# Top-MLP tail moved from PE and ScalarE to VectorE, with the step order, the table and weight splits and the index load rescheduled

A Trainium2 kernel in raw Bass, reviewed for correctness before it was run.

## The reference

~~~python
import numpy as np
import jax
import jax.numpy as jnp
def _softmax(x, axis=-1):
    return jax.nn.softmax(x, axis=axis)
def _gelu(x):
    return jax.nn.gelu(x, approximate=True)
def _silu(x):
    return jax.nn.silu(x)
def _sigmoid(x):
    return jax.nn.sigmoid(x)
def _layernorm(x, axis=-1, eps=1e-05):
    m = jnp.mean(x, axis=axis, keepdims=True)
    v = jnp.var(x, axis=axis, keepdims=True)
    return (x - m) / jnp.sqrt(v + eps)
def _scatter_add(tgt, idx, src, axis=0):
    return tgt.at[idx].add(src)
def _segment_sum(src, seg, n):
    return jax.ops.segment_sum(src, seg, n)
kernel_name = 'mk_dlrm_tower_d1_rec_r8_24401c'
def setup_inputs(seed: int=0):
    np.random.seed(seed)
    _w = jnp.asarray
    def _rec_inputs():
        import jax
        import jax.numpy as jnp
        _tk = jax.random.key(seed)
        dense_ctx = jax.random.normal(jax.random.fold_in(_tk, 190), (2048, 16), jnp.float32)
        ids = jnp.stack([jax.random.randint(jax.random.fold_in(_tk, 200 + f), (2048,), 0, v, jnp.int32) for f, v in enumerate([1250, 1000, 1250, 1250, 1250, 1250, 125000, 12500, 1000, 1250, 12500, 1250, 1000, 1250, 12500, 12500, 12500, 1000, 1000, 1250, 1000, 1250, 1000, 1250, 1000, 1250, 1250])], axis=1)
        tbl_0 = 0.05 * jax.random.normal(jax.random.fold_in(_tk, 500 + 0), (1250, 128), jnp.float32)
        tbl_1 = 0.05 * jax.random.normal(jax.random.fold_in(_tk, 500 + 1), (1000, 128), jnp.float32)
        tbl_2 = 0.05 * jax.random.normal(jax.random.fold_in(_tk, 500 + 2), (1250, 128), jnp.float32)
        tbl_3 = 0.05 * jax.random.normal(jax.random.fold_in(_tk, 500 + 3), (1250, 128), jnp.float32)
        tbl_4 = 0.05 * jax.random.normal(jax.random.fold_in(_tk, 500 + 4), (1250, 128), jnp.float32)
        tbl_5 = 0.05 * jax.random.normal(jax.random.fold_in(_tk, 500 + 5), (1250, 128), jnp.float32)
        tbl_6 = 0.05 * jax.random.normal(jax.random.fold_in(_tk, 500 + 6), (125000, 128), jnp.float32)
        tbl_7 = 0.05 * jax.random.normal(jax.random.fold_in(_tk, 500 + 7), (12500, 128), jnp.float32)
        tbl_8 = 0.05 * jax.random.normal(jax.random.fold_in(_tk, 500 + 8), (1000, 128), jnp.float32)
        tbl_9 = 0.05 * jax.random.normal(jax.random.fold_in(_tk, 500 + 9), (1250, 128), jnp.float32)
        tbl_10 = 0.05 * jax.random.normal(jax.random.fold_in(_tk, 500 + 10), (12500, 128), jnp.float32)
        tbl_11 = 0.05 * jax.random.normal(jax.random.fold_in(_tk, 500 + 11), (1250, 128), jnp.float32)
        tbl_12 = 0.05 * jax.random.normal(jax.random.fold_in(_tk, 500 + 12), (1000, 128), jnp.float32)
        tbl_13 = 0.05 * jax.random.normal(jax.random.fold_in(_tk, 500 + 13), (1250, 128), jnp.float32)
        tbl_14 = 0.05 * jax.random.normal(jax.random.fold_in(_tk, 500 + 14), (12500, 128), jnp.float32)
        tbl_15 = 0.05 * jax.random.normal(jax.random.fold_in(_tk, 500 + 15), (12500, 128), jnp.float32)
        tbl_16 = 0.05 * jax.random.normal(jax.random.fold_in(_tk, 500 + 16), (12500, 128), jnp.float32)
        tbl_17 = 0.05 * jax.random.normal(jax.random.fold_in(_tk, 500 + 17), (1000, 128), jnp.float32)
        tbl_18 = 0.05 * jax.random.normal(jax.random.fold_in(_tk, 500 + 18), (1000, 128), jnp.float32)
        tbl_19 = 0.05 * jax.random.normal(jax.random.fold_in(_tk, 500 + 19), (1250, 128), jnp.float32)
        tbl_20 = 0.05 * jax.random.normal(jax.random.fold_in(_tk, 500 + 20), (1000, 128), jnp.float32)
        tbl_21 = 0.05 * jax.random.normal(jax.random.fold_in(_tk, 500 + 21), (1250, 128), jnp.float32)
        tbl_22 = 0.05 * jax.random.normal(jax.random.fold_in(_tk, 500 + 22), (1000, 128), jnp.float32)
        tbl_23 = 0.05 * jax.random.normal(jax.random.fold_in(_tk, 500 + 23), (1250, 128), jnp.float32)
        tbl_24 = 0.05 * jax.random.normal(jax.random.fold_in(_tk, 500 + 24), (1000, 128), jnp.float32)
        tbl_25 = 0.05 * jax.random.normal(jax.random.fold_in(_tk, 500 + 25), (1250, 128), jnp.float32)
        tbl_26 = 0.05 * jax.random.normal(jax.random.fold_in(_tk, 500 + 26), (1250, 128), jnp.float32)
        _rk = jax.random.fold_in(_tk, 7)
        W_top1 = 0.0521996 * jax.random.normal(jax.random.fold_in(_tk, 801), (367, 512), jnp.float32)
        W_top2 = 0.0441942 * jax.random.normal(jax.random.fold_in(_tk, 802), (512, 256), jnp.float32)
        W_top3 = 0.0625 * jax.random.normal(jax.random.fold_in(_tk, 803), (256, 1), jnp.float32)
        b_top1 = jnp.zeros((512,), jnp.float32)
        b_top2 = jnp.zeros((256,), jnp.float32)
        return (dense_ctx, ids, tbl_0, tbl_1, tbl_2, tbl_3, tbl_4, tbl_5, tbl_6, tbl_7, tbl_8, tbl_9, tbl_10, tbl_11, tbl_12, tbl_13, tbl_14, tbl_15, tbl_16, tbl_17, tbl_18, tbl_19, tbl_20, tbl_21, tbl_22, tbl_23, tbl_24, tbl_25, tbl_26, W_top1, b_top1, W_top2, b_top2, W_top3)
    dense_ctx, ids, tbl_0, tbl_1, tbl_2, tbl_3, tbl_4, tbl_5, tbl_6, tbl_7, tbl_8, tbl_9, tbl_10, tbl_11, tbl_12, tbl_13, tbl_14, tbl_15, tbl_16, tbl_17, tbl_18, tbl_19, tbl_20, tbl_21, tbl_22, tbl_23, tbl_24, tbl_25, tbl_26, W_top1, b_top1, W_top2, b_top2, W_top3 = _rec_inputs()
    def _L0_rec_setup():
        import jax, jax.numpy as jnp
        import numpy as np
        NUM_FEATURES = 27
        EMBED_DIM = 128
        BATCH = 4096
        key = jax.random.key(seed)
        inputs = jax.random.normal(key, (BATCH, NUM_FEATURES, EMBED_DIM), dtype=jnp.float32)
        return {'inputs': inputs}
    _L0_rec_all = _L0_rec_setup()
    _L0_rec_in = {k: v for k, v in _L0_rec_all.items() if k in ()}
    del _L0_rec_all
    return {'dense_ctx': dense_ctx, 'ids': ids, 'tbl_0': tbl_0, 'tbl_1': tbl_1, 'tbl_2': tbl_2, 'tbl_3': tbl_3, 'tbl_4': tbl_4, 'tbl_5': tbl_5, 'tbl_6': tbl_6, 'tbl_7': tbl_7, 'tbl_8': tbl_8, 'tbl_9': tbl_9, 'tbl_10': tbl_10, 'tbl_11': tbl_11, 'tbl_12': tbl_12, 'tbl_13': tbl_13, 'tbl_14': tbl_14, 'tbl_15': tbl_15, 'tbl_16': tbl_16, 'tbl_17': tbl_17, 'tbl_18': tbl_18, 'tbl_19': tbl_19, 'tbl_20': tbl_20, 'tbl_21': tbl_21, 'tbl_22': tbl_22, 'tbl_23': tbl_23, 'tbl_24': tbl_24, 'tbl_25': tbl_25, 'tbl_26': tbl_26, 'W_top1': W_top1, 'b_top1': b_top1, 'W_top2': W_top2, 'b_top2': b_top2, 'W_top3': W_top3}
def reference(dense_ctx, ids, tbl_0, tbl_1, tbl_2, tbl_3, tbl_4, tbl_5, tbl_6, tbl_7, tbl_8, tbl_9, tbl_10, tbl_11, tbl_12, tbl_13, tbl_14, tbl_15, tbl_16, tbl_17, tbl_18, tbl_19, tbl_20, tbl_21, tbl_22, tbl_23, tbl_24, tbl_25, tbl_26, W_top1, b_top1, W_top2, b_top2, W_top3):
    import jax
    import jax.numpy as jnp
    def _L0_rec_ref(inputs):
        import jax, jax.numpy as jnp
        import numpy as np
        NUM_FEATURES = 27
        EMBED_DIM = 128
        BATCH = 4096
        interactions = jnp.einsum('bnd,bmd->bnm', inputs, inputs)
        n = inputs.shape[1]
        i, j = jnp.triu_indices(n, k=1)
        return interactions[:, i, j]
    e = jnp.stack([tbl_0[ids[:, 0]], tbl_1[ids[:, 1]], tbl_2[ids[:, 2]], tbl_3[ids[:, 3]], tbl_4[ids[:, 4]], tbl_5[ids[:, 5]], tbl_6[ids[:, 6]], tbl_7[ids[:, 7]], tbl_8[ids[:, 8]], tbl_9[ids[:, 9]], tbl_10[ids[:, 10]], tbl_11[ids[:, 11]], tbl_12[ids[:, 12]], tbl_13[ids[:, 13]], tbl_14[ids[:, 14]], tbl_15[ids[:, 15]], tbl_16[ids[:, 16]], tbl_17[ids[:, 17]], tbl_18[ids[:, 18]], tbl_19[ids[:, 19]], tbl_20[ids[:, 20]], tbl_21[ids[:, 21]], tbl_22[ids[:, 22]], tbl_23[ids[:, 23]], tbl_24[ids[:, 24]], tbl_25[ids[:, 25]], tbl_26[ids[:, 26]]], axis=1)
    z = _L0_rec_ref(e)
    z = z.reshape(z.shape[0], -1)
    h = jnp.concatenate([z, dense_ctx], axis=1)
    h = jnp.maximum(h @ W_top1 + b_top1, 0.0)
    h = jnp.maximum(h @ W_top2 + b_top2, 0.0)
    y = h @ W_top3
    return y
_drawn_inputs = setup_inputs
def setup_inputs(seed=0):
    import zlib
    import numpy as np
    out = dict(_drawn_inputs(seed))
    spreads = {'b_top1': (0.0, 0.1), 'b_top2': (0.0, 0.1)}
    factors = {}
    for name, (base, spread) in spreads.items():
        noise = np.random.default_rng([zlib.crc32(name.encode()), seed]).standard_normal(out[name].shape)
        drawn = base * np.exp(spread * noise) if base else spread * noise
        out[name] = jnp.asarray(drawn.astype(out[name].dtype))
    for name, factor in factors.items():
        out[name] = (out[name] * factor).astype(out[name].dtype)
    return out
~~~

## The kernel before

This version passed the check below.

~~~python
from contextlib import ExitStack
import numpy as np
import concourse.bass as bass
from concourse import mybir
P = 128
FEATURES = 27
DIM = 128
BATCH = 2048
CTX = 16
HID1, HID2 = 512, 256
TILES = BATCH // P
GROUP = 2
GROUPS = TILES // GROUP
WIDE = GROUP * P
QUAD = 32
QUADS = P // QUAD
P_GRAM = (QUADS - 1) * QUAD + FEATURES
SLOT = 7
UNIT_SETS = 8
UNIT = UNIT_SETS * QUADS
UNITS = WIDE // UNIT
TILE_UNITS = UNITS // GROUP
SHARE_UNITS = 2
SHARES = UNITS // SHARE_UNITS
SMALL_ROWS = 1000
CHUNKS = 8
ROWS_P = SMALL_ROWS // CHUNKS
SMALL = 8
RAW = 5
LARGE = FEATURES - SMALL
TURNS = (LARGE + 3) // 4
SMALL_TURNS = (SMALL + 1) // 2
GROUP_TURNS = SMALL_TURNS + GROUP * TURNS
PER_BANK = GROUP_TURNS // 2
ONEHOTS = [(SMALL + 1) // 2, SMALL // 2]
CTX_AT = P - QUAD
def turn_slots(k):
    return min(4, LARGE - 4 * k)
STEPS = [("tile", 0, 0), ("tile", 0, 1), ("layer1", 0), ("small", 4), ("tile", 0, 2), ("layer1", 1),
         ("tile", 0, 3), ("small", 6), ("tile", 0, 4), ("layer1", 2), ("unit", 0), ("layer1", 3),
         ("tile", 1, 0), ("unit", 1), ("layer2", 0), ("tile", 1, 1), ("unit", 2), ("tile", 1, 2),
         ("tile", 1, 3), ("unit", 3), ("tile", 1, 4), ("layer2", 1), ("unit", 4), ("unit", 5),
         ("next small", 0), ("unit", 6), ("unit", 7), ("next small", 2), ("layer3",)]
ORDER = [("small", 0), ("small", 2)] + [step for step in STEPS if step[0] in ("small", "tile")]
WEIGHTS_AFTER = {0: [0, 1], 1: [2, 3], 2: range(4, RAW), TILE_UNITS: range(RAW, SLOT)}
def turn_tables(k):
    return range(k, min(k + 2, SMALL))
def small_turn(k):
    return ORDER.index(("small", k - k % 2))
def tile_turn(s, k):
    return ORDER.index(("tile", s, k))
def tower(nc, ids, ids_small, large_tables, small_tables, ctx_t, w1, w1_sides, b1, w2, b2, w3, out):
    fp32, fp32r, int32 = mybir.dt.float32, mybir.dt.float32r, mybir.dt.int32
    ACT = mybir.ActivationFunctionType
    ALU = mybir.AluOpType
    with ExitStack() as stack:
        def sb(name, shape, dt=fp32):
            return stack.enter_context(nc.sbuf_tensor(name, shape, dt))
        def sem(name):
            return stack.enter_context(nc.semaphore(name))
        ids_sb = sb("ids_sb", [P, TILES * LARGE], int32)
        ids_now = sb("ids_now", [P, GROUP, LARGE], int32)
        rows = sb("rows", [P, GROUP, LARGE, DIM])
        ctx_sb = sb("ctx_sb", [P, BATCH])
        ids_wide = sb("ids_wide", [P, SMALL, WIDE], int32)
        raw = sb("raw", [P, RAW, HID1])
        sides = sb("sides", [P, 2, SLOT])
        row_int = sb("row_int", [P, CHUNKS], int32)
        table_h = sb("table_h", [P, SMALL, CHUNKS, DIM], fp32r)
        table_l = sb("table_l", [P, SMALL, CHUNKS, DIM], fp32r)
        onehot = sb("onehot", [P, 2, CHUNKS, WIDE], fp32r)
        emb = sb("emb", [P, WIDE, QUAD])
        inter = sb("inter", [P, SLOT, WIDE])
        inter_h = sb("inter_h", [P, SLOT, WIDE], fp32r)
        inter_l = sb("inter_l", [P, SLOT, WIDE], fp32r)
        hid1 = sb("hid1", [P, HID1 // P, WIDE])
        hid2 = sb("hid2", [P, HID2 // P, WIDE])
        raw_table = emb[:, :, :].rearrange("p b f -> p (b f)").rearrange("p (n c) -> p n c", c=CHUNKS * DIM)
        w2_sb = sb("w2_sb", [P, HID1 // P, HID2])
        w1_sb = sb("w1_sb", [P, SLOT, HID1], fp32r)
        w3_sb = sb("w3_sb", [P, HID2 // P])
        b1_sb = sb("b1_sb", [P, HID1 // P])
        b2_sb = sb("b2_sb", [P, HID2 // P])
        ident = sb("ident", [P, P])
        zero = sb("zero", [P, 1])
        y_sb = sb("y_sb", [P, TILES])
        ps_t = [stack.enter_context(nc.psum_tensor(f"ps_t{i}", [P, 4 * P], fp32)) for i in range(2)]
        ps_g = [stack.enter_context(nc.psum_tensor(f"ps_g{i}", [P, UNIT_SETS, P], fp32)) for i in range(2)]
        ps_h = [stack.enter_context(nc.psum_tensor(f"ps_h{i}", [P, 2 * WIDE], fp32)) for i in range(2)]
        ids_in = sem("ids_in")
        ids_staged = sem("ids_staged")
        pool_passed = sem("pool_passed")
        ctx_sides_in = sem("ctx_sides_in")
        weights_in = sem("weights_in")
        table_in = [sem(f"table_in_{n}") for n in range(SMALL)]
        table_high = sem("table_high")
        table_split = sem("table_split")
        w1_in = [sem(f"w1_in_{j}") for j in range(SLOT)]
        w1_high = sem("w1_high")
        w1_split = sem("w1_split")
        const_zero = sem("const_zero")
        const_made = sem("const_made")
        pads_zero = sem("pads_zero")
        ids_wide_in = [sem(f"ids_wide_in_{i}") for i in range(SMALL_TURNS)]
        onehot_ready = [sem(f"onehot_ready_{i}") for i in range(2)]
        onehot_used = [sem(f"onehot_used_{i}") for i in range(2)]
        rows_in = [[sem(f"rows_in_{s}_{k}") for k in range(TURNS)] for s in range(GROUP)]
        transposed = sem("transposed")
        turn_out = [sem(f"turn_out_{i}") for i in range(2)]
        unit_done = sem("unit_done")
        unit_out_act = sem("unit_out_act")
        unit_out_dve = sem("unit_out_dve")
        inter_high = sem("inter_high")
        inter_low = sem("inter_low")
        layer1_done = sem("layer1_done")
        layer1_out = sem("layer1_out")
        layer2_done = sem("layer2_done")
        layer2_out = sem("layer2_out")
        layer3_done = sem("layer3_done")
        layer3_out = sem("layer3_out")
        out_stored = sem("out_stored")
        def copy_blocks(copy, u, which, done):
            for j in which:
                for q in range(QUADS):
                    n = min(SLOT, FEATURES - q * SLOT)
                    to = inter[QUAD * q:QUAD * q + FEATURES, 0:n, u * UNIT:(u + 1) * UNIT]
                    last = copy(to.rearrange("p m (c b) -> p b c m", b=QUADS)[:, j],
                                ps_g[u % 2][QUAD * j:QUAD * j + FEATURES, :,
                                            j * FEATURES + q * SLOT:j * FEATURES + q * SLOT + n])
            last.then_inc(done, 1)
        block = stack.enter_context(nc.Block())
        @block.sync
        def _(sp):
            def load_ids(k, g):
                tables = turn_tables(k)
                sp.dma_start(ids_wide[0:ROWS_P, k:tables[-1] + 1, :],
                             ids_small[k:tables[-1] + 1, bass.ds(g * WIDE, WIDE)].unsqueeze(0)
                             .to_broadcast([ROWS_P, len(tables), WIDE])).then_inc(ids_wide_in[k // 2], 16)
            def load_next_ids(g):
                for k in range(0, SMALL, 2):
                    end = turn_tables(k)[-1]
                    sp.wait_ge(onehot_ready[end % 2], (g - 1) * ONEHOTS[end % 2] + (k // 2 + 1))
                    load_ids(k, g)
            def load_w1(j):
                sp.dma_start(raw[:, j % RAW, :], w1[:, j, :]).then_inc(w1_in[j], 16)
            sp.dma_start(ids_sb[:, :], ids).then_inc(ids_in, 16)
            load_ids(0, 0)
            for n in range(SMALL):
                sp.dma_start(raw_table[0:ROWS_P, n, :], small_tables[n].rearrange("(p c) d -> p (c d)", c=CHUNKS)
                             ).then_inc(table_in[n], 16)
            for k in range(2, SMALL, 2):
                load_ids(k, 0)
            sp.dma_start(sides[:, :, :], w1_sides).then_inc(ctx_sides_in, 16)
            for copy in range(2):
                sp.dma_start(ctx_sb[CTX_AT + copy * CTX:CTX_AT + (copy + 1) * CTX, :], ctx_t
                             ).then_inc(ctx_sides_in, 16)
            sp.dma_start(w2_sb[:, :, :], w2).then_inc(weights_in, 16)
            sp.dma_start(b1_sb[:, :], b1).then_inc(weights_in, 16)
            sp.dma_start(b2_sb[:, :], b2).then_inc(weights_in, 16)
            sp.dma_start(w3_sb[:, :], w3).then_inc(weights_in, 16)
            for j in range(RAW):
                load_w1(j)
            load_next_ids(1)
            for j in range(RAW, SLOT):
                sp.wait_ge(w1_split, j + 1 - RAW)
                load_w1(j)
            with sp.Fori(2, GROUPS) as g:
                load_next_ids(g)
            sp.wait_ge(layer3_out, GROUPS + 1)
            sp.dma_start(out, y_sb[:, :]).then_inc(out_stored, 16)
            sp.wait_ge(out_stored, 16)
        @block.gpsimd
        def _(pool):
            def gather_tile(indices, s):
                for i in range(LARGE):
                    nc.gpsimd.indirect_dma_start(
                        rows[:, s, i, :], None, large_tables[i],
                        bass.IndirectOffsetOnAxis(ap=indices[:, i:i + 1], axis=0),
                    ).then_inc(rows_in[s][i // 4], 16)
            nc.gpsimd.memset(ident[:, :], 0.0).then_inc(const_zero, 1)
            nc.gpsimd.memset(zero[:, :], 0.0).then_inc(const_made, 1)
            pool.wait_ge(const_zero, 1)
            nc.gpsimd.affine_select(out=ident[:, :], in_=ident[:, :], compare_op=ALU.not_equal, fill=1.0,
                                    base=0, pattern=[[-1, P]], channel_multiplier=1).then_inc(const_made, 1)
            nc.gpsimd.iota(row_int[:, :], pattern=[[1, CHUNKS]], base=0,
                           channel_multiplier=CHUNKS).then_inc(const_made, 1)
            pool.wait_ge(ids_in, 16)
            for s in range(GROUP):
                gather_tile(ids_sb[:, s * LARGE:(s + 1) * LARGE], s)
            with pool.Fori(1, GROUPS) as g:
                for s in range(GROUP):
                    pool.wait_ge(ids_staged, (g - 1) * GROUP + (s + 1))
                    pool.sem_inc(pool_passed, 1)
                    gather_tile(ids_now[:, s, :], s)
        @block.tensor
        def _(pe):
            def look_up_small(k, g):
                turn = small_turn(k)
                pe.wait_ge(onehot_ready[k % 2], g * ONEHOTS[k % 2] + (k // 2 + 1))
                if k % 2 == 0:
                    pe.wait_ge(turn_out[turn % 2], g * PER_BANK + (turn // 2 + 1))
                to = ps_t[turn % 2][:, (k % 2) * WIDE:(k % 2 + 1) * WIDE]
                for c in range(CHUNKS):
                    for part in (table_h, table_l):
                        last = nc.tensor.matmul(to, part[0:ROWS_P, k, c, :], onehot[0:ROWS_P, k % 2, c, :],
                                                start=(c == 0 and part is table_h),
                                                stop=(c == CHUNKS - 1 and part is table_l))
                last.then_inc(onehot_used[k % 2], 1)
            def transpose(s, k, g):
                turn = tile_turn(s, k)
                pe.wait_ge(rows_in[s][k], (g + 1) * (16 * turn_slots(k)))
                pe.wait_ge(turn_out[turn % 2], g * PER_BANK + (turn // 2 + 1))
                for i in range(turn_slots(k)):
                    last = nc.tensor.transpose(ps_t[turn % 2][:, i * P:(i + 1) * P], rows[:, s, 4 * k + i, :],
                                               ident[:, :])
                last.then_inc(transposed, 1)
            def layer1(c, g):
                if c == 0:
                    pe.wait_ge(inter_high, (g + 1) * SHARES)
                    pe.wait_ge(layer3_out, g + 1)
                elif c >= 2:
                    pe.wait_ge(layer1_out, g * (HID1 // P) + (c - 1))
                for part in (inter_h, inter_l):
                    if part is inter_l and c == 0:
                        pe.wait_ge(inter_low, (g + 1) * SHARES)
                    for j in range(SLOT):
                        last = nc.tensor.matmul(ps_h[c % 2][:, 0:WIDE], w1_sb[:, j, c * P:(c + 1) * P], part[:, j, :],
                                                start=(j == 0 and part is inter_h),
                                                stop=(j == SLOT - 1 and part is inter_l))
                last.then_inc(layer1_done, 1)
            def layer2(c, g):
                if c == 0:
                    pe.wait_ge(layer1_out, g * (HID1 // P) + (HID1 // P - 1))
                for j in range(HID1 // P):
                    if j == HID1 // P - 1 and c == 0:
                        pe.wait_ge(layer1_out, (g + 1) * (HID1 // P))
                    last = nc.tensor.matmul(ps_h[c][:, 0:WIDE], w2_sb[:, j, c * P:(c + 1) * P], hid1[:, j, :],
                                            start=(j == 0), stop=(j == HID1 // P - 1))
                last.then_inc(layer2_done, 1)
            def layer3(g):
                pe.wait_ge(layer2_out, (g + 1) * (HID2 // P))
                for s in range(GROUP):
                    for j in range(HID2 // P):
                        last = nc.tensor.matmul(ps_h[0][:, s:s + 1], hid2[:, j, s * P:(s + 1) * P], w3_sb[:, j:j + 1],
                                                start=(j == 0), stop=(j == HID2 // P - 1))
                last.then_inc(layer3_done, 1)
            def multiply(u, g):
                pe.wait_ge(unit_out_act, g * UNITS + (u + 1))
                pe.wait_ge(unit_out_dve, g * UNITS + (u + 1))
                for c in range(UNIT_SETS):
                    b = u * UNIT + c * QUADS
                    last = nc.tensor.matmul(
                        ps_g[u % 2][0:P_GRAM, c, 0:QUADS * FEATURES].rearrange("p (b f) -> p b f", b=QUADS),
                        emb[:, b:b + QUADS, :].rearrange("p b f -> p (b f)")[:, 0:P_GRAM],
                        emb[:, b:b + QUADS, 0:FEATURES], start=True, stop=True)
                last.then_inc(unit_done, 1)
            def embeddings_whole(turns, g):
                pe.wait_ge(turn_out[0], g * PER_BANK + ((turns + 1) // 2 + 1))
                pe.wait_ge(turn_out[1], g * PER_BANK + (turns // 2 + 1))
            def look_up_pair(k, g):
                for i in turn_tables(k):
                    look_up_small(i, g)
            def group(g, first=False, final=False):
                for kind, *which in STEPS:
                    if kind == "tile":
                        transpose(*which, g)
                    elif kind == "small":
                        if first:
                            pe.wait_ge(table_split, turn_tables(*which)[-1] + 1)
                        look_up_pair(*which, g)
                    elif kind == "unit":
                        if which[0] == 0:
                            embeddings_whole(tile_turn(1, 0), g)
                        if which[0] == TILE_UNITS:
                            embeddings_whole(GROUP_TURNS, g)
                        multiply(*which, g)
                    elif kind == "next small" and not final:
                        look_up_pair(*which, g + 1)
                    elif kind == "layer1" and not first:
                        layer1(*which, g - 1)
                    elif kind == "layer2" and not first:
                        layer2(*which, g - 1)
                    elif kind == "layer3" and not first:
                        layer3(g - 1)
            pe.wait_ge(const_made, 3)
            for k in range(4):
                pe.wait_ge(table_split, k + 1)
                look_up_small(k, 0)
            pe.wait_ge(pads_zero, 1)
            group(0, first=True)
            pe.wait_ge(w1_split, SLOT)
            pe.wait_ge(weights_in, 16 * 4)
            with pe.Fori(1, GROUPS - 1) as g:
                group(g)
            group(GROUPS - 1, final=True)
            for c in range(HID1 // P):
                layer1(c, GROUPS - 1)
            for c in range(HID2 // P):
                layer2(c, GROUPS - 1)
            layer3(GROUPS - 1)
        @block.scalar
        def _(act):
            def copy_small(k, g):
                turn, tables = small_turn(k), turn_tables(k)
                end, n = tables[-1], len(tables)
                act.wait_ge(onehot_used[end % 2], g * ONEHOTS[end % 2] + (k // 2 + 2))
                nc.scalar.copy(emb[:, :, LARGE + k:LARGE + k + n],
                               ps_t[turn % 2][:, 0:n * WIDE].rearrange("p (f b) -> p b f", f=n)
                               ).then_inc(turn_out[turn % 2], 1)
            def copy_tile(s, k, g, final):
                turn, n = tile_turn(s, k), turn_slots(k)
                act.wait_ge(transposed, g * (GROUP * TURNS) + (s * TURNS + k + 1))
                nc.scalar.copy(emb[:, s * P:(s + 1) * P, 4 * k:4 * k + n],
                               ps_t[turn % 2][:, 0:n * P].rearrange("p (f b) -> p b f", f=n)
                               ).then_inc(turn_out[turn % 2], 1)
                if k == TURNS - 1 and not final:
                    nc.scalar.copy(ids_now[:, s, :], ids_sb[:, bass.ds((g + 1) * (GROUP * LARGE) + s * LARGE, LARGE)]
                                   ).then_inc(ids_staged, 1)
            def layer1_act(c, g):
                act.wait_ge(layer1_done, g * (HID1 // P) + (c + 1))
                nc.scalar.activation(hid1[:, c, :], ps_h[c % 2][:, 0:WIDE], ACT.Relu, bias=b1_sb[:, c:c + 1]
                                     ).then_inc(layer1_out, 1)
            def layer2_act(c, g):
                act.wait_ge(layer2_done, g * (HID2 // P) + (c + 1))
                nc.scalar.activation(hid2[:, c, :], ps_h[c][:, 0:WIDE], ACT.Relu, bias=b2_sb[:, c:c + 1]
                                     ).then_inc(layer2_out, 1)
            def layer3_act(g):
                act.wait_ge(layer3_done, g + 1)
                nc.scalar.copy(y_sb[:, bass.ds(g * GROUP, GROUP)], ps_h[0][:, 0:GROUP]).then_inc(layer3_out, 1)
            def split_high(s, g):
                act.wait_ge(unit_out_act, g * UNITS + (s + 1) * SHARE_UNITS + 2)
                act.wait_ge(unit_out_dve, g * UNITS + (s + 1) * SHARE_UNITS + 2)
                share = slice(s * SHARE_UNITS * UNIT, (s + 1) * SHARE_UNITS * UNIT)
                nc.scalar.copy(inter_h[:, :, share], inter[:, :, share]).then_inc(inter_high, 1)
            def high_weights(j):
                act.wait_ge(w1_in[j], 16)
                nc.scalar.activation(w1_sb[:, j, :], raw[:, j % RAW, :], ACT.Copy, scale=sides[:, 0, j:j + 1]
                                     ).then_inc(w1_high, 1)
            def group(g, first=False, final=False):
                for i, (kind, *which) in enumerate(STEPS):
                    if kind == "tile":
                        copy_tile(*which, g, final)
                    elif kind == "small":
                        copy_small(*which, g)
                    elif kind == "unit":
                        u = which[0]
                        act.wait_ge(unit_done, g * UNITS + (u + 1))
                        if u == 0:
                            nc.scalar.copy(inter[CTX_AT:P, SLOT - 1, :], ctx_sb[CTX_AT:P, bass.ds(g * WIDE, WIDE)])
                        copy_blocks(nc.scalar.copy, u, (2, 3), unit_out_act)
                        if u > 0 and u % SHARE_UNITS == 0:
                            split_high(u // SHARE_UNITS - 1, g)
                        if u == UNITS - 1:
                            if not final:
                                copy_small(0, g + 1)
                            split_high(SHARES - 1, g)
                    elif kind == "next small" and which[0] == 2 and not final:
                        copy_small(2, g + 1)
                    elif kind == "layer1" and not first:
                        layer1_act(*which, g - 1)
                    elif kind == "layer2" and not first:
                        layer2_act(*which, g - 1)
                    elif kind == "layer3" and not first:
                        layer3_act(g - 1)
                    if first and kind in ("tile", "small"):
                        turn = ORDER.index((kind, *which))
                        for j in {**{2 + j: [j] for j in range(RAW)},
                                  GROUP_TURNS - 1: range(RAW, SLOT)}.get(turn, []):
                            high_weights(j)
            act.sem_inc(unit_out_act, 2)
            act.sem_inc(turn_out[0], 1)
            act.sem_inc(turn_out[1], 1)
            act.sem_inc(layer3_out, 1)
            act.wait_ge(const_made, 3)
            nc.scalar.copy(inter[:, :, :], zero[:, :].unsqueeze(2).to_broadcast([P, SLOT, WIDE]))
            for n in range(SMALL):
                act.wait_ge(table_in[n], 16)
                nc.scalar.copy(table_h[0:ROWS_P, n, :, :].rearrange("p c d -> p (c d)"), raw_table[0:ROWS_P, n, :]
                               ).then_inc(table_high, 1)
            act.wait_ge(ids_in, 16)
            act.wait_ge(ctx_sides_in, 48)
            act.wait_ge(table_split, SMALL)
            nc.scalar.copy(emb[:, :, FEATURES:QUAD], zero[:, :].unsqueeze(2).to_broadcast([P, WIDE, QUAD - FEATURES])
                           ).then_inc(pads_zero, 1)
            for k in (0, 2):
                copy_small(k, 0)
            group(0, first=True)
            act.wait_ge(weights_in, 16 * 4)
            with act.Fori(1, GROUPS - 1) as g:
                group(g)
            group(GROUPS - 1, final=True)
            for c in range(HID1 // P):
                layer1_act(c, GROUPS - 1)
            for c in range(HID2 // P):
                layer2_act(c, GROUPS - 1)
            layer3_act(GROUPS - 1)
        @block.vector
        def _(dve):
            def compare(k, g):
                dve.wait_ge(ids_wide_in[k // 2], 16 * (g + 1))
                dve.wait_ge(onehot_used[k % 2], g * ONEHOTS[k % 2] + (k // 2 + 1))
                nc.vector.tensor_tensor(
                    onehot[0:ROWS_P, k % 2, :, :],
                    ids_wide[0:ROWS_P, k, :].unsqueeze(1).to_broadcast([ROWS_P, CHUNKS, WIDE]),
                    row_int[0:ROWS_P, :].unsqueeze(2).to_broadcast([ROWS_P, CHUNKS, WIDE]),
                    ALU.is_equal).then_inc(onehot_ready[k % 2], 1)
            def split_table(n):
                dve.wait_ge(table_high, n + 1)
                high = table_h[0:ROWS_P, n, :, :].rearrange("p c d -> p (c d)").bitcast(fp32)
                nc.vector.tensor_tensor(table_l[0:ROWS_P, n, :, :].rearrange("p c d -> p (c d)"),
                                        raw_table[0:ROWS_P, n, :], high, ALU.subtract).then_inc(table_split, 1)
            def split_weights(j):
                dve.wait_ge(w1_high, j + 1)
                nc.vector.scalar_tensor_tensor(w1_sb[:, j, :], raw[:, j % RAW, :], sides[:, 1, j:j + 1],
                                               w1_sb[:, j, :].bitcast(fp32), ALU.mult, ALU.subtract
                                               ).then_inc(w1_split, 1)
            def split_low(s, g):
                dve.wait_ge(inter_high, g * SHARES + (s + 1))
                share = slice(s * SHARE_UNITS * UNIT, (s + 1) * SHARE_UNITS * UNIT)
                nc.vector.tensor_tensor(inter_l[:, :, share], inter[:, :, share], inter_h[:, :, share].bitcast(fp32),
                                        ALU.subtract).then_inc(inter_low, 1)
            def group(g, first=False, final=False):
                compare(4, g)
                if not first:
                    split_low(SHARES - 1, g - 1)
                for k in range(5, SMALL):
                    compare(k, g)
                if not final:
                    for k in range(2):
                        compare(k, g + 1)
                for u in range(UNITS):
                    dve.wait_ge(unit_done, g * UNITS + (u + 1))
                    copy_blocks(nc.vector.tensor_copy, u, (0, 1), unit_out_dve)
                    if first:
                        for j in WEIGHTS_AFTER.get(u, []):
                            split_weights(j)
                    if u > 0 and u % SHARE_UNITS == 0:
                        split_low(u // SHARE_UNITS - 1, g)
                    if u == TILE_UNITS + 1 and not final:
                        for k in range(2, 4):
                            compare(k, g + 1)
            dve.sem_inc(onehot_used[0], 1)
            dve.sem_inc(onehot_used[1], 1)
            dve.sem_inc(unit_out_dve, 2)
            dve.wait_ge(const_made, 3)
            for k in range(2):
                compare(k, 0)
            for n in range(SMALL):
                split_table(n)
            for k in range(2, 4):
                compare(k, 0)
            group(0, first=True)
            with dve.Fori(1, GROUPS - 1) as g:
                group(g)
            group(GROUPS - 1, final=True)
            split_low(SHARES - 1, GROUPS - 1)
def spread_rows(w_top1, order):
    w = np.zeros((P, SLOT, HID1), w_top1.dtype)
    place = np.argsort(order)
    n, m = (place[i] for i in np.triu_indices(FEATURES, k=1))
    w[QUAD * (m // SLOT) + n, m % SLOT] = w_top1[:len(n)]
    w[QUAD * (n // SLOT) + m, n % SLOT] = w_top1[:len(n)]
    w[CTX_AT:CTX_AT + CTX, SLOT - 1] = w_top1[len(n):]
    w[CTX_AT + CTX:P, SLOT - 1] = w_top1[len(n):]
    return w
def low_places():
    low = np.zeros((P, SLOT), np.float32)
    for q in range(QUADS):
        for j in range(SLOT):
            low[QUAD * q + min(SLOT * q + j, QUAD):QUAD * (q + 1), j] = 1.0
    low[CTX_AT:P, SLOT - 1] = np.arange(QUAD) >= CTX
    return low
def kernel(**inputs):
    import concourse.bacc as bacc
    from concourse.bass_utils import run_bass_kernel_spmd
    nc = bacc.Bacc("TRN2", target_bir_lowering=False, num_devices=1)
    arrays = {}
    def dram(name, a):
        arrays[name] = a = np.ascontiguousarray(a)
        return nc.dram_tensor(name, a.shape, mybir.dt.from_np(a.dtype), kind="ExternalInput").ap()
    x = {name: np.asarray(a) for name, a in inputs.items()}
    tables = [x[f"tbl_{f}"] for f in range(FEATURES)]
    small = [f for f in range(FEATURES) if len(tables[f]) == SMALL_ROWS][:SMALL]
    large = [f for f in range(FEATURES) if f not in small]
    low = low_places()
    out = nc.dram_tensor("y", (BATCH, 1), mybir.dt.float32, kind="ExternalOutput").ap()
    by_tile = x["ids"].reshape(P, TILES, FEATURES)
    tower(
        nc,
        dram("ids", by_tile[:, :, large].reshape(P, TILES * LARGE)),
        dram("ids_small", by_tile[:, :, small].transpose(2, 1, 0).reshape(SMALL, BATCH)),
        [dram(f"tbl_{f}", tables[f]) for f in large],
        [dram(f"tbl_{f}", tables[f]) for f in small],
        dram("dense_ctx", x["dense_ctx"].reshape(P, TILES, CTX).transpose(2, 1, 0).reshape(CTX, BATCH)),
        dram("w1", spread_rows(x["W_top1"], large + small)),
        dram("w1_sides", np.stack([2 * low - 1, low], axis=1)),
        dram("b1", x["b_top1"].reshape(HID1 // P, P).T),
        dram("w2", x["W_top2"].reshape(HID1 // P, P, HID2).transpose(1, 0, 2)),
        dram("b2", x["b_top2"].reshape(HID2 // P, P).T),
        dram("w3", x["W_top3"].reshape(HID2 // P, P).T),
        out.rearrange("(p t) o -> p (t o)", p=P),
    )
    results = run_bass_kernel_spmd(nc, [arrays], core_ids=[0]).results[0]
    return results["y"]
~~~

## The change

Layer 2 now puts the batch on partitions, so one 256-column matmul chain per tile leaves whole hidden rows in PSUM. VectorE adds the bias, and then applies the ReLU, multiplies by the broadcast last-layer weights and sums in one accumulating instruction, which removes layer 3 from PE and both evacuations from ScalarE. The next group's first lookups, the last `split_low`, the table splits and the late weight splits also move so that fewer waits fall on the critical path. The id load goes to the ScalarE DMA queue so it does not share the SP queue with the tables.

~~~diff
--- before.py
+++ after.py
@@ -35,15 +35,17 @@
 ONEHOTS = [(SMALL + 1) // 2, SMALL // 2]
 CTX_AT = P - QUAD
 def turn_slots(k):
     return min(4, LARGE - 4 * k)
-STEPS = [("tile", 0, 0), ("tile", 0, 1), ("layer1", 0), ("small", 4), ("tile", 0, 2), ("layer1", 1),
+STEPS = [("tile", 0, 0), ("layer1", 0), ("tile", 0, 1), ("small", 4), ("tile", 0, 2), ("layer1", 1),
          ("tile", 0, 3), ("small", 6), ("tile", 0, 4), ("layer1", 2), ("unit", 0), ("layer1", 3),
          ("tile", 1, 0), ("unit", 1), ("layer2", 0), ("tile", 1, 1), ("unit", 2), ("tile", 1, 2),
-         ("tile", 1, 3), ("unit", 3), ("tile", 1, 4), ("layer2", 1), ("unit", 4), ("unit", 5),
-         ("next small", 0), ("unit", 6), ("unit", 7), ("next small", 2), ("layer3",)]
+         ("tile", 1, 3), ("unit", 3), ("tile", 1, 4), ("next small", 0), ("unit", 4), ("unit", 5),
+         ("unit", 6), ("unit", 7), ("layer2", 1), ("next small", 2)]
 ORDER = [("small", 0), ("small", 2)] + [step for step in STEPS if step[0] in ("small", "tile")]
-WEIGHTS_AFTER = {0: [0, 1], 1: [2, 3], 2: range(4, RAW), TILE_UNITS: range(RAW, SLOT)}
+HIGH_AFTER_TURN = {2: [0], 3: [1], 4: [2], 5: [3], 6: [4], GROUP_TURNS - 1: [5, 6]}
+SPLIT_AFTER_UNIT = {0: [0, 1], 1: [2, 3], 2: [4], TILE_UNITS + 1: [5, 6]}
+TABLES_FIRST = 5
 def turn_tables(k):
     return range(k, min(k + 2, SMALL))
 def small_turn(k):
     return ORDER.index(("small", k - k % 2))
@@ -73,15 +75,16 @@
         inter = sb("inter", [P, SLOT, WIDE])
         inter_h = sb("inter_h", [P, SLOT, WIDE], fp32r)
         inter_l = sb("inter_l", [P, SLOT, WIDE], fp32r)
         hid1 = sb("hid1", [P, HID1 // P, WIDE])
-        hid2 = sb("hid2", [P, HID2 // P, WIDE])
+        hid2 = sb("hid2", [P, HID2])
+        products = sb("products", [P, HID2])
         raw_table = emb[:, :, :].rearrange("p b f -> p (b f)").rearrange("p (n c) -> p n c", c=CHUNKS * DIM)
         w2_sb = sb("w2_sb", [P, HID1 // P, HID2])
         w1_sb = sb("w1_sb", [P, SLOT, HID1], fp32r)
-        w3_sb = sb("w3_sb", [P, HID2 // P])
+        w3_sb = sb("w3_sb", [P, HID2])
         b1_sb = sb("b1_sb", [P, HID1 // P])
-        b2_sb = sb("b2_sb", [P, HID2 // P])
+        b2_sb = sb("b2_sb", [P, HID2])
         ident = sb("ident", [P, P])
         zero = sb("zero", [P, 1])
         y_sb = sb("y_sb", [P, TILES])
         ps_t = [stack.enter_context(nc.psum_tensor(f"ps_t{i}", [P, 4 * P], fp32)) for i in range(2)]
@@ -115,9 +118,8 @@
         layer1_done = sem("layer1_done")
         layer1_out = sem("layer1_out")
         layer2_done = sem("layer2_done")
         layer2_out = sem("layer2_out")
-        layer3_done = sem("layer3_done")
         layer3_out = sem("layer3_out")
         out_stored = sem("out_stored")
         def copy_blocks(copy, u, which, done):
             for j in which:
@@ -142,9 +144,8 @@
                     sp.wait_ge(onehot_ready[end % 2], (g - 1) * ONEHOTS[end % 2] + (k // 2 + 1))
                     load_ids(k, g)
             def load_w1(j):
                 sp.dma_start(raw[:, j % RAW, :], w1[:, j, :]).then_inc(w1_in[j], 16)
-            sp.dma_start(ids_sb[:, :], ids).then_inc(ids_in, 16)
             load_ids(0, 0)
             for n in range(SMALL):
                 sp.dma_start(raw_table[0:ROWS_P, n, :], small_tables[n].rearrange("(p c) d -> p (c d)", c=CHUNKS)
                              ).then_inc(table_in[n], 16)
@@ -155,19 +156,19 @@
                 sp.dma_start(ctx_sb[CTX_AT + copy * CTX:CTX_AT + (copy + 1) * CTX, :], ctx_t
                              ).then_inc(ctx_sides_in, 16)
             sp.dma_start(w2_sb[:, :, :], w2).then_inc(weights_in, 16)
             sp.dma_start(b1_sb[:, :], b1).then_inc(weights_in, 16)
-            sp.dma_start(b2_sb[:, :], b2).then_inc(weights_in, 16)
-            sp.dma_start(w3_sb[:, :], w3).then_inc(weights_in, 16)
+            sp.dma_start(b2_sb[:, :], b2.to_broadcast([P, HID2])).then_inc(weights_in, 16)
+            sp.dma_start(w3_sb[:, :], w3.to_broadcast([P, HID2])).then_inc(weights_in, 16)
             for j in range(RAW):
                 load_w1(j)
             load_next_ids(1)
             for j in range(RAW, SLOT):
                 sp.wait_ge(w1_split, j + 1 - RAW)
                 load_w1(j)
             with sp.Fori(2, GROUPS) as g:
                 load_next_ids(g)
-            sp.wait_ge(layer3_out, GROUPS + 1)
+            sp.wait_ge(layer3_out, TILES)
             sp.dma_start(out, y_sb[:, :]).then_inc(out_stored, 16)
             sp.wait_ge(out_stored, 16)
         @block.gpsimd
         def _(pool):
@@ -216,9 +217,9 @@
                 last.then_inc(transposed, 1)
             def layer1(c, g):
                 if c == 0:
                     pe.wait_ge(inter_high, (g + 1) * SHARES)
-                    pe.wait_ge(layer3_out, g + 1)
+                    pe.wait_ge(layer2_out, g * GROUP + 1)
                 elif c >= 2:
                     pe.wait_ge(layer1_out, g * (HID1 // P) + (c - 1))
                 for part in (inter_h, inter_l):
                     if part is inter_l and c == 0:
@@ -227,24 +228,17 @@
                         last = nc.tensor.matmul(ps_h[c % 2][:, 0:WIDE], w1_sb[:, j, c * P:(c + 1) * P], part[:, j, :],
                                                 start=(j == 0 and part is inter_h),
                                                 stop=(j == SLOT - 1 and part is inter_l))
                 last.then_inc(layer1_done, 1)
-            def layer2(c, g):
-                if c == 0:
+            def layer2(s, g):
+                if s == 0:
                     pe.wait_ge(layer1_out, g * (HID1 // P) + (HID1 // P - 1))
                 for j in range(HID1 // P):
-                    if j == HID1 // P - 1 and c == 0:
+                    if j == HID1 // P - 1 and s == 0:
                         pe.wait_ge(layer1_out, (g + 1) * (HID1 // P))
-                    last = nc.tensor.matmul(ps_h[c][:, 0:WIDE], w2_sb[:, j, c * P:(c + 1) * P], hid1[:, j, :],
+                    last = nc.tensor.matmul(ps_h[s][:, 0:HID2], hid1[:, j, s * P:(s + 1) * P], w2_sb[:, j, :],
                                             start=(j == 0), stop=(j == HID1 // P - 1))
                 last.then_inc(layer2_done, 1)
-            def layer3(g):
-                pe.wait_ge(layer2_out, (g + 1) * (HID2 // P))
-                for s in range(GROUP):
-                    for j in range(HID2 // P):
-                        last = nc.tensor.matmul(ps_h[0][:, s:s + 1], hid2[:, j, s * P:(s + 1) * P], w3_sb[:, j:j + 1],
-                                                start=(j == 0), stop=(j == HID2 // P - 1))
-                last.then_inc(layer3_done, 1)
             def multiply(u, g):
                 pe.wait_ge(unit_out_act, g * UNITS + (u + 1))
                 pe.wait_ge(unit_out_dve, g * UNITS + (u + 1))
                 for c in range(UNIT_SETS):
@@ -279,10 +273,8 @@
                     elif kind == "layer1" and not first:
                         layer1(*which, g - 1)
                     elif kind == "layer2" and not first:
                         layer2(*which, g - 1)
-                    elif kind == "layer3" and not first:
-                        layer3(g - 1)
             pe.wait_ge(const_made, 3)
             for k in range(4):
                 pe.wait_ge(table_split, k + 1)
                 look_up_small(k, 0)
@@ -294,11 +286,10 @@
                 group(g)
             group(GROUPS - 1, final=True)
             for c in range(HID1 // P):
                 layer1(c, GROUPS - 1)
-            for c in range(HID2 // P):
-                layer2(c, GROUPS - 1)
-            layer3(GROUPS - 1)
+            for s in range(GROUP):
+                layer2(s, GROUPS - 1)
         @block.scalar
         def _(act):
             def copy_small(k, g):
                 turn, tables = small_turn(k), turn_tables(k)
@@ -319,15 +310,8 @@
             def layer1_act(c, g):
                 act.wait_ge(layer1_done, g * (HID1 // P) + (c + 1))
                 nc.scalar.activation(hid1[:, c, :], ps_h[c % 2][:, 0:WIDE], ACT.Relu, bias=b1_sb[:, c:c + 1]
                                      ).then_inc(layer1_out, 1)
-            def layer2_act(c, g):
-                act.wait_ge(layer2_done, g * (HID2 // P) + (c + 1))
-                nc.scalar.activation(hid2[:, c, :], ps_h[c][:, 0:WIDE], ACT.Relu, bias=b2_sb[:, c:c + 1]
-                                     ).then_inc(layer2_out, 1)
-            def layer3_act(g):
-                act.wait_ge(layer3_done, g + 1)
-                nc.scalar.copy(y_sb[:, bass.ds(g * GROUP, GROUP)], ps_h[0][:, 0:GROUP]).then_inc(layer3_out, 1)
             def split_high(s, g):
                 act.wait_ge(unit_out_act, g * UNITS + (s + 1) * SHARE_UNITS + 2)
                 act.wait_ge(unit_out_dve, g * UNITS + (s + 1) * SHARE_UNITS + 2)
                 share = slice(s * SHARE_UNITS * UNIT, (s + 1) * SHARE_UNITS * UNIT)
@@ -336,9 +320,9 @@
                 act.wait_ge(w1_in[j], 16)
                 nc.scalar.activation(w1_sb[:, j, :], raw[:, j % RAW, :], ACT.Copy, scale=sides[:, 0, j:j + 1]
                                      ).then_inc(w1_high, 1)
             def group(g, first=False, final=False):
-                for i, (kind, *which) in enumerate(STEPS):
+                for kind, *which in STEPS:
                     if kind == "tile":
                         copy_tile(*which, g, final)
                     elif kind == "small":
                         copy_small(*which, g)
@@ -357,29 +341,24 @@
                     elif kind == "next small" and which[0] == 2 and not final:
                         copy_small(2, g + 1)
                     elif kind == "layer1" and not first:
                         layer1_act(*which, g - 1)
-                    elif kind == "layer2" and not first:
-                        layer2_act(*which, g - 1)
-                    elif kind == "layer3" and not first:
-                        layer3_act(g - 1)
                     if first and kind in ("tile", "small"):
-                        turn = ORDER.index((kind, *which))
-                        for j in {**{2 + j: [j] for j in range(RAW)},
-                                  GROUP_TURNS - 1: range(RAW, SLOT)}.get(turn, []):
+                        for j in HIGH_AFTER_TURN.get(ORDER.index((kind, *which)), []):
                             high_weights(j)
+            act.dma_start(ids_sb[:, :], ids).then_inc(ids_in, 16)
             act.sem_inc(unit_out_act, 2)
             act.sem_inc(turn_out[0], 1)
             act.sem_inc(turn_out[1], 1)
-            act.sem_inc(layer3_out, 1)
+            act.sem_inc(layer2_out, 1)
             act.wait_ge(const_made, 3)
             nc.scalar.copy(inter[:, :, :], zero[:, :].unsqueeze(2).to_broadcast([P, SLOT, WIDE]))
             for n in range(SMALL):
                 act.wait_ge(table_in[n], 16)
                 nc.scalar.copy(table_h[0:ROWS_P, n, :, :].rearrange("p c d -> p (c d)"), raw_table[0:ROWS_P, n, :]
                                ).then_inc(table_high, 1)
             act.wait_ge(ids_in, 16)
-            act.wait_ge(ctx_sides_in, 48)
+            act.wait_ge(ctx_sides_in, 16 * 3)
             act.wait_ge(table_split, SMALL)
             nc.scalar.copy(emb[:, :, FEATURES:QUAD], zero[:, :].unsqueeze(2).to_broadcast([P, WIDE, QUAD - FEATURES])
                            ).then_inc(pads_zero, 1)
             for k in (0, 2):
@@ -390,11 +369,8 @@
                 group(g)
             group(GROUPS - 1, final=True)
             for c in range(HID1 // P):
                 layer1_act(c, GROUPS - 1)
-            for c in range(HID2 // P):
-                layer2_act(c, GROUPS - 1)
-            layer3_act(GROUPS - 1)
         @block.vector
         def _(dve):
             def compare(k, g):
                 dve.wait_ge(ids_wide_in[k // 2], 16 * (g + 1))
@@ -418,43 +394,56 @@
                 dve.wait_ge(inter_high, g * SHARES + (s + 1))
                 share = slice(s * SHARE_UNITS * UNIT, (s + 1) * SHARE_UNITS * UNIT)
                 nc.vector.tensor_tensor(inter_l[:, :, share], inter[:, :, share], inter_h[:, :, share].bitcast(fp32),
                                         ALU.subtract).then_inc(inter_low, 1)
+            def score(s, g):
+                dve.wait_ge(layer2_done, g * GROUP + (s + 1))
+                nc.vector.tensor_tensor(hid2[:, :], ps_h[s][:, 0:HID2], b2_sb[:, :], ALU.add).then_inc(layer2_out, 1)
+                dve.wait_ge(layer2_out, g * GROUP + (s + 2))
+                nc.vector.scalar_tensor_tensor(products[:, :], hid2[:, :], 0.0, w3_sb[:, :], ALU.max, ALU.mult,
+                                               accum_out=y_sb[:, bass.ds(g * GROUP + s, 1)]).then_inc(layer3_out, 1)
             def group(g, first=False, final=False):
-                compare(4, g)
-                if not first:
-                    split_low(SHARES - 1, g - 1)
-                for k in range(5, SMALL):
+                for k in range(4, SMALL):
                     compare(k, g)
                 if not final:
                     for k in range(2):
                         compare(k, g + 1)
                 for u in range(UNITS):
+                    if u == TILE_UNITS and not final:
+                        compare(2, g + 1)
                     dve.wait_ge(unit_done, g * UNITS + (u + 1))
                     copy_blocks(nc.vector.tensor_copy, u, (0, 1), unit_out_dve)
                     if first:
-                        for j in WEIGHTS_AFTER.get(u, []):
+                        for j in SPLIT_AFTER_UNIT.get(u, []):
                             split_weights(j)
                     if u > 0 and u % SHARE_UNITS == 0:
                         split_low(u // SHARE_UNITS - 1, g)
+                    if u == 2 and not first:
+                        score(0, g - 1)
                     if u == TILE_UNITS + 1 and not final:
-                        for k in range(2, 4):
-                            compare(k, g + 1)
+                        compare(3, g + 1)
+                if not first:
+                    score(1, g - 1)
+                split_low(SHARES - 1, g)
             dve.sem_inc(onehot_used[0], 1)
             dve.sem_inc(onehot_used[1], 1)
             dve.sem_inc(unit_out_dve, 2)
             dve.wait_ge(const_made, 3)
             for k in range(2):
                 compare(k, 0)
-            for n in range(SMALL):
+            for n in range(TABLES_FIRST):
                 split_table(n)
             for k in range(2, 4):
                 compare(k, 0)
+            for n in range(TABLES_FIRST, SMALL):
+                split_table(n)
             group(0, first=True)
+            dve.wait_ge(weights_in, 16 * 4)
             with dve.Fori(1, GROUPS - 1) as g:
                 group(g)
             group(GROUPS - 1, final=True)
-            split_low(SHARES - 1, GROUPS - 1)
+            for s in range(GROUP):
+                score(s, GROUPS - 1)
 def spread_rows(w_top1, order):
     w = np.zeros((P, SLOT, HID1), w_top1.dtype)
     place = np.argsort(order)
     n, m = (place[i] for i in np.triu_indices(FEATURES, k=1))
@@ -495,10 +484,10 @@
         dram("w1", spread_rows(x["W_top1"], large + small)),
         dram("w1_sides", np.stack([2 * low - 1, low], axis=1)),
         dram("b1", x["b_top1"].reshape(HID1 // P, P).T),
         dram("w2", x["W_top2"].reshape(HID1 // P, P, HID2).transpose(1, 0, 2)),
-        dram("b2", x["b_top2"].reshape(HID2 // P, P).T),
-        dram("w3", x["W_top3"].reshape(HID2 // P, P).T),
+        dram("b2", x["b_top2"].reshape(1, HID2)),
+        dram("w3", x["W_top3"].reshape(1, HID2)),
         out.rearrange("(p t) o -> p (t o)", p=P),
     )
     results = run_bass_kernel_spmd(nc, [arrays], core_ids=[0]).results[0]
     return results["y"]
~~~

## The check

The check is the build for the chip, then a run in the instruction-level simulator with its race detector on. The run must end, and the outputs must be finite and agree with the reference within bounds. The ways it can end:

A. it passes
B. a data race: two accesses to the same memory (SBUF, PSUM or DRAM) that nothing orders, a PSUM bank conflict among them
C. a semaphore race: a wait that different increments can meet, or an increment or clear that is not ordered with a wait and can change what the wait sees
D. deadlock or hang: instructions wait on each other for ever, whether the build finds the cycle, the simulator stops, or the run times out
E. NaN or inf turns up in an output or on the way
F. wrong values: finite, but they differ from the reference by more than the check allows
G. a read of memory that was never written or still holds another tile's data, or an access out of bounds
H. the build refuses the kernel: no space, an operand or instruction that the hardware rules do not allow, or a check of the builder such as low-precision accumulation
I. the chip stops the program with an error

## The review, before the run

**`layer2_out`.** ScalarE adds 1 at the start and each `score` adds 1, so the value after `score(s, g)` is 2g+s+2. That is exactly what `dve.wait_ge(layer2_out, g * GROUP + (s + 2))` asks for, and it closes the read of `hid2` after its write on the same engine. `layer1(0, g)` waits for 2g+1, which means both scores of g-1 have read `ps_h[0]` and `ps_h[1]`. VectorE's first increment depends on PE having passed its wait for 1, so only ScalarE's increment can meet that wait. `onehot_used` already mixes two engines in this way.

**`layer2_done` and `layer3_out`.** `layer2_done` gains two per group, and the waits 2g+1 and 2g+2 match. `layer3_out` gains 16 in all, against `sp.wait_ge(layer3_out, TILES)`.

**`ps_h` and `hid1`.** `layer2(0)` starts after three `layer1_out`, so bank 0 is drained. It waits for the fourth before j=3, so bank 1 is drained before `layer2(1)`. The next write of `hid1` follows a `layer1` that PE issues after `layer2(1)`.

**Early "next small" 0.** Its wait on `turn_out[0]` is 7(g+1)+1 = 7g+8, which is the copy of turn 12, so `ps_t[0]` is free. Turn 13 sits in the other bank. ScalarE still writes `emb` for g+1 only after `unit_done` of unit 7.

**Compares.** `compare(2, g+1)` before unit 4 needs `lookup(0, g+1)`. PE issues that lookup before unit 4, and it needs only compares already made and ScalarE's copy of turn 12. `compare(3, g+1)` follows at unit 5. SP still reloads `ids_wide` only after the odd compare of each pair.

**End of group.** `score(1, g-1)` needs `layer2(1, g-1)`, which PE issues after unit 7 and which waits on nothing new. `split_low(3, g)` then needs `split_high(3, g)`, which follows `copy_small(0, g+1)`, whose lookup is already issued. There is no cycle. ScalarE's context write to all columns of `inter` in the next group stays behind this `split_low`, through compares 4 to 7, PE's lookups and `unit_done`.

**Prologue.** Five tables are split before compares 2 and 3. Those need only lookups 0 and 1, hence splits 1 and 2. ScalarE waits at turn 13 for w1 slices 5 and 6. These need splits 0 and 1, made after unit 0, and compare 7. Splits 5 and 6 at unit 5 come after that, and unit 5 needs ScalarE's copies only through unit 3.

**Loads.** `weights_in` receives four DMAs against a wait for 64, and VectorE now waits on it before the first score. `ids_in` has one DMA and both its readers wait. Broadcasting a size-1 dimension has precedent in `zero`.

**Layout.** `hid1[:, j, s*P:(s+1)*P]` as the stationary operand gives batch rows on partitions and 256 fp32 columns, half a bank. `w2[p, j, n]` is W[128j+p, n]. Column 2g+s of `y_sb` is the same sample order as before.

**Space.** SBUF comes to about 210,950 bytes per partition, up from 208,916. The Trainium skill's SBUF page gives roughly 208 KiB (212,992) usable, so it fits with about 2 KB spare. PSUM stays at 8 banks.

**Least trusted place.** This is `score`. In the loop, consecutive scores are separated by semaphore chains. In the epilogue, `score(1, 7)` overwrites `hid2` straight after `score(0, 7)` read it, with only VectorE's program order between them. The Trainium skill's VectorE page records same-engine read-after-write hazards; this is write-after-read on a strict FIFO engine, so the older reads come first. `products` is covered, because the second product waits for the intervening add. The other doubt is `accum_out` at a register-held column. With both ALU ops occupied, the accumulation has to be the plain sum the kernel needs, and dynamic outputs are already used on ScalarE.

Chances: A 82%, B 5%, C 2%, D 2%, E 1%, F 3%, G 1%, H 3%, I 1%.

Forecast: A

## The result

The version failed with a data race.

~~~text
RaceCondition: Single-core race (core 0)
WRITE(hid2) without proper synchronization with prior op READ(hid2) which is DVE instruction #653, but this WRITE is only synchronized with DVE instructions through #652.
Prior Instruction I-2480 : DVE TensorScalarPtr wait:S[layer2_out]>=16 out=[dt.float32@products_set:[[256, 128], [1, 256]], dt.float32@y_sb_set+14:[[16, 128], [1, 1]]] in=[dt.float32@hid2_set:[[256, 128], [1, 256]], 0, dt.float32@w3_sb_set:[[256, 128], [1, 256]]] op0=AluOpType.max reverse0=False op1=AluOpType.mult reverse1=False apply_transpose=False is_tensor_scalar_addr=False is_scalar_tensor_tensor=True is_tensor_tensor_scan=False negate_second_output=False  update:S[layer3_out]++1
Current Instruction I-2482 : DVE TensorTensor wait:S[layer2_done]>=16 out=[dt.float32@hid2_set:[[256, 128], [1, 256]]] in=[dt.float32@ps_h1_set:[[512, 128], [1, 256]], dt.float32@b2_sb_set:[[256, 128], [1, 256]]] op=AluOpType.add  update:S[layer2_out]++1
~~~

## The repair

A later version passed the same check. Against the failing version:

~~~diff
--- before.py
+++ after.py
@@ -76,8 +76,7 @@
         inter_h = sb("inter_h", [P, SLOT, WIDE], fp32r)
         inter_l = sb("inter_l", [P, SLOT, WIDE], fp32r)
         hid1 = sb("hid1", [P, HID1 // P, WIDE])
-        hid2 = sb("hid2", [P, HID2])
-        products = sb("products", [P, HID2])
+        hid2 = sb("hid2", [P, GROUP, HID2])
         raw_table = emb[:, :, :].rearrange("p b f -> p (b f)").rearrange("p (n c) -> p n c", c=CHUNKS * DIM)
         w2_sb = sb("w2_sb", [P, HID1 // P, HID2])
         w1_sb = sb("w1_sb", [P, SLOT, HID1], fp32r)
@@ -397,9 +396,9 @@
                                         ALU.subtract).then_inc(inter_low, 1)
             def score(s, g):
                 dve.wait_ge(layer2_done, g * GROUP + (s + 1))
-                nc.vector.tensor_tensor(hid2[:, :], ps_h[s][:, 0:HID2], b2_sb[:, :], ALU.add).then_inc(layer2_out, 1)
+                nc.vector.tensor_tensor(hid2[:, s, :], ps_h[s][:, 0:HID2], b2_sb[:, :], ALU.add).then_inc(layer2_out, 1)
                 dve.wait_ge(layer2_out, g * GROUP + (s + 2))
-                nc.vector.scalar_tensor_tensor(products[:, :], hid2[:, :], 0.0, w3_sb[:, :], ALU.max, ALU.mult,
+                nc.vector.scalar_tensor_tensor(hid2[:, s, :], hid2[:, s, :], 0.0, w3_sb[:, :], ALU.max, ALU.mult,
                                                accum_out=y_sb[:, bass.ds(g * GROUP + s, 1)]).then_inc(layer3_out, 1)
             def group(g, first=False, final=False):
                 for k in range(4, SMALL):
~~~

## Which parts matter

Each of these was run through the same check:

- only the part of the repair at lines 400 to 402 (from `nc.vector.tensor_tensor(hid2[:, :], ps_h[s][:, 0:HID2], b2_sb[:, :], A`) of the failing version: was refused by the build ("IndexError: too many indices for AP: access pattern is 2-dimensional, but 3 were indexed /   line 373, in tower: @block.vector /   line 442, in _: group(g)")

## Why

The race is between the two `score` calls at the end of the vector program:

`for s in range(GROUP):`
`    score(s, GROUPS - 1)`

Both use one buffer, `hid2 = sb("hid2", [P, HID2])`. In `score`, the `tensor_tensor` add writes `hid2[:, :]`, and the `scalar_tensor_tensor` reads it and increments only `layer3_out`.

The message fixes the trips. There are 16 tiles in 8 groups, so the last group is g=7. The prior instruction waits for `layer2_out` at 16. By `dve.wait_ge(layer2_out, g * GROUP + (s + 2))` that is 14+0+2, so it is the product of `score(0, 7)`. Its accumulator output at `y_sb_set+14` agrees. The current instruction waits for `layer2_done` at 16, which by `g * GROUP + (s + 1)` is 14+1+1, so it is the add of `score(1, 7)`.

Two waits could have ordered the add after that read, and neither does.

- `layer2_out` at 16 is ScalarE's one increment plus fifteen adds. The fifteenth is the add of `score(0, 7)`. That covers VectorE through this add, which the code places directly before the product. This matches "only synchronized with DVE instructions through #652", with #653 the product.
- `layer2_done` at 16 comes from `layer2(1, 7)` on PE. For s=1, `layer2` waits for nothing, and it follows `layer2(0, 7)` directly. It can finish while the product of `score(0, 7)` is still reading `hid2`.

`layer3_out` alone records that the product is done, and only SP waits on it, at `TILES`. The detector does not take the place of two instructions in the VectorE stream as order.

Inside `group` the pair is ordered. `score(0, g-1)` follows unit 2 and `score(1, g-1)` follows unit 7. PE's `multiply(5)` waits for `unit_out_dve` at 8g+6. With the initial 2 this needs the copy of unit 3, which VectorE makes after `score(0, g-1)`. VectorE then waits for `unit_done` of unit 5 before it reaches `score(1, g-1)`. `score(1, 6)` to `score(0, 7)` is closed too. `layer1(0, 7)` waits for `inter_low` at 32, which includes the last `split_low`, issued after `score(1, 6)`. So only the last pair in the program stands bare.

The repair gives each tile of the group its own half: `hid2 = sb("hid2", [P, GROUP, HID2])`, with the add writing `hid2[:, s, :]` and the product reading `hid2[:, s, :]`. The two epilogue calls then share no byte of `hid2`. A half is next used one group later, behind the chains above. This is a cure, because it removes the conflict and does not hide it.

The declaration and the new indices must go together. Lines 400 to 402 alone were refused by the build with "too many indices for AP", because `hid2` was still two-dimensional.

Dropping `products` and writing the product in place has no part in curing this race. By size it offsets the second half of `hid2`, 1024 bytes per partition each way, so SBUF use does not change. A version with two halves and `products` kept was not run.

A smaller cure would be `dve.wait_ge(layer3_out, g * GROUP + s)` before the add. `layer3_out` stands at 2g+s once all earlier products are done (not run).

The evidence does not settle whether further races lay behind the first report in the failing version. The repaired version passed with everything else in the change left as it was.

## On a chip

Not settled. The Trainium skill's VectorE page measures stale same-engine reads after a write and says an instruction that is not held may start before earlier ones finish, but it measures no write overtaking an older read. If the add did overtake, the scores of the last group's first tile could be summed in part from its second tile's rows; the skill's strict in-order queue for this engine makes that look unlikely, but it proves nothing.

## The review in hindsight

The review found the exact pair: "`score(1, 7)` overwrites `hid2` straight after `score(0, 7)` read it, with only VectorE's program order between them". It then closed the doubt with "this is write-after-read on a strict FIFO engine, so the older reads come first" and forecast A, with B at 5%. That step treated in-order issue as completion, and took for granted that the check would accept it. The check runs with the race detector on.

The code itself showed the gap. The product's only signal is `layer3_out`, which VectorE never waits on. `layer2` waits for nothing when s is 1, and in the epilogue it follows `layer2(0, 7)` directly, so there `layer2_done` says nothing about the earlier product. The line just above the product, `dve.wait_ge(layer2_out, g * GROUP + (s + 2))`, orders two consecutive VectorE instructions with a semaphore, so this kernel does not lean on program order there.

The review was right that consecutive scores inside the loop are separated and that `products` is covered by the second product's wait for the intervening add.

## What to carry to other kernels

When a stage moves onto one engine and uses a single scratch buffer, list every pair of consecutive uses, the epilogue included. For each pair, name the semaphore wait or explicit drain that proves the earlier read has finished. Program order on the engine did not count for this check, for a write after a read either. Work that sits between two uses in the loop may supply the order and be missing in the tail, where the calls come back to back. Here a second buffer half closed the gap, because the next use of each half is still ordered by other waits; check that too before copying the remedy. A wait on the reader's own semaphore is another candidate, not run here.
